# A change to a kernel

A Trainium2 kernel in Tile for eight cores. Each change is traced through the code before it is run; then its result is given, and at the end why.

## The inputs

From the reference program:

~~~python
kernel_name = 'mk_sandwich_d1_jaxref_r8_531cce'
~~~

The reference program's inputs, by name, type and shape, before any split over the cores:

~~~text
L0_attn_x: bfloat16 [4, 1024, 128]
L0_attn_wq: bfloat16 [128, 32]
L0_attn_bq: bfloat16 [32]
L0_attn_wqc: bfloat16 [32, 0]
L0_attn_bqc: bfloat16 [0]
L0_attn_wqr: bfloat16 [128, 128]
L0_attn_bqr: bfloat16 [128]
L0_attn_wkv: bfloat16 [128, 32]
L0_attn_bkv: bfloat16 [32]
L0_attn_wkr: bfloat16 [128, 128]
L0_attn_bkr: bfloat16 [128]
L0_attn_wkc: bfloat16 [32, 0]
L0_attn_bkc: bfloat16 [0]
L0_attn_wv: bfloat16 [32, 128]
L0_attn_bv: bfloat16 [128]
L0_attn_wo: bfloat16 [128, 128]
L0_attn_bo: bfloat16 [128]
L0_ffn_ln_scale: bfloat16 [128]
L0_ffn_ln_bias: bfloat16 [128]
L0_ffn_gate_w: bfloat16 [8, 128]
L0_ffn_Wg: bfloat16 [8, 128, 256]
L0_ffn_Wu: bfloat16 [8, 128, 256]
L0_ffn_Wd: bfloat16 [8, 256, 128]
L0_ffn_sWg: bfloat16 [128, 256]
L0_ffn_sWu: bfloat16 [128, 256]
L0_ffn_sWd: bfloat16 [256, 128]
~~~

## The kernel

This version passes the check below.

~~~python
import math
import numpy as np
import ml_dtypes
import concourse.bass as bass
import concourse.tile as tile
from concourse import mybir
F32 = mybir.dt.float32
BF16 = mybir.dt.bfloat16
ACT = mybir.ActivationFunctionType
ALU = mybir.AluOpType
NE = 8
SCALE = 1.0 / math.sqrt(8.0)
def input_shard_spec():
    return {"L0_attn_x": (("core_a", "core_b"), None, None)}
def _tables():
    inv = 1.0 / 10000.0 ** (np.arange(0, 128, 2, dtype=np.float32) / 128)
    ang = np.arange(1024, dtype=np.float32)[:, None] * inv[None, :]
    emb = np.concatenate([ang, ang], axis=-1)
    cos = np.cos(emb).T.astype(np.float32)
    sin = np.sin(emb).T.astype(np.float32)
    sin[:64] *= -1.0
    cs = np.stack([cos, sin], axis=1)
    own = cs.reshape(128, 2, 4, 2, 2, 64)
    csk = cs.reshape(128, 2, 4, 256)
    csm = np.stack([np.concatenate([csk, own[:, :, :, :, h, :].reshape(128, 2, 4, 128)], axis=3).transpose(0, 2, 1, 3)
                    for h in range(2)])
    i = np.arange(128)[:, None] % 64
    k = np.arange(128)[None, :]
    ml = np.stack([np.where((k - 64 * h >= 1) & (np.minimum(k - 64 * h - 1, 63) == i), -30000.0, 0.0) for h in range(2)])
    mr = (i >= np.arange(64)[None, :]).astype(np.float32)
    dm = np.concatenate([ml, np.stack([mr, mr])], axis=2)
    bf = ml_dtypes.bfloat16
    return csm.astype(bf), dm.astype(bf)
def kernel(tc, ins, outs):
    nc = tc.nc
    out = outs[0]
    g = {k: ins["L0_" + k] for k in (
        "attn_x", "attn_wqr", "attn_bqr", "attn_wkv", "attn_bkv", "attn_wkr", "attn_bkr",
        "attn_wv", "attn_bv", "attn_wo", "attn_bo", "ffn_ln_scale", "ffn_ln_bias",
        "ffn_gate_w", "ffn_Wg", "ffn_Wu", "ffn_Wd", "ffn_sWg", "ffn_sWu", "ffn_sWd")}
    x = g["attn_x"]
    csm_np, dm_np = _tables()
    csm_d = nc.inline_tensor(csm_np, name="csm_tab")
    dm_d = nc.inline_tensor(dm_np, name="dm_tab")
    idb_d = nc.inline_tensor(np.eye(128).astype(ml_dtypes.bfloat16), name="idb_tab")
    idf_d = nc.inline_tensor(np.eye(128).astype(np.float32), name="idf_tab")
    pm = np.zeros((128, 8), np.float32)
    for p in range(128):
        pm[p, (p // 8) % 8] = 1.0
    pm_d = nc.inline_tensor(np.repeat(pm[:, :, None], 128, axis=2).astype(ml_dtypes.bfloat16), name="pm_tab")
    half = nc.sync.partition_id() % 2
    half_pe = nc.tensor.partition_id() % 2
    from contextlib import ExitStack
    with ExitStack() as es:
        cst = es.enter_context(tc.sbuf_pool(name="cst", bufs=1))
        wrk = es.enter_context(tc.sbuf_pool(name="wrk", bufs=2))
        hpool = es.enter_context(tc.sbuf_pool(name="hp", bufs=4))
        ppool = es.enter_context(tc.sbuf_pool(name="pp", bufs=8))
        big = es.enter_context(tc.psum_pool(name="big", bufs=2))
        accp = es.enter_context(tc.psum_pool(name="accp", bufs=1))
        gup = es.enter_context(tc.psum_pool(name="gup", bufs=2))
        sml = es.enter_context(tc.psum_pool(name="sml", bufs=1))
        def T(shape, dt, name):
            return cst.tile(shape, dt, name=name)
        xk = T([128, 8, 128], BF16, "xk")
        xr = x[0].rearrange("(j p) e -> p j e", p=128)
        idb = T([128, 128], BF16, "idb")
        wk = T([128, 192], BF16, "wk")
        wq = T([128, 192], BF16, "wq")
        csm = T([128, 4, 2, 384], BF16, "csm")
        brow = T([128, 4, 192], BF16, "brow")
        oneb = T([128, 256], BF16, "oneb")
        rowb = T([10, 128], BF16, "rowb")
        wkv = T([128, 128], BF16, "wkv")
        wv = T([128, 128], BF16, "wv")
        xo = T([128, 4, 128], BF16, "xo")
        dm = T([128, 192], BF16, "dm")
        pmk = T([128, 8, 128], BF16, "pmk")
        idf = T([128, 128], F32, "idf")
        wob = T([128, 128], BF16, "wob")
        bo1 = T([1, 128], BF16, "bo1")
        vz = T([128, 8, 4, 160], BF16, "vz")
        epsc = T([128, 1], F32, "epsc")
        dum = T([128, 1], F32, "dum")
        nc.vector.memset(epsc[:], 1e-5)
        nc.vector.memset(oneb[:], 1.0)
        nc.gpsimd.memset(brow[:].bitcast(F32), 0.0)
        nc.gpsimd.memset(wkv[:], 0.0)
        nc.gpsimd.memset(wv[:], 0.0)
        dps = gup.tile([128, 512], F32, name="dps", tag="gu")
        for n in range(15):
            nc.tensor.matmul(dps[:, 0:256], lhsT=oneb[:, 0:128], rhs=oneb[:], start=True, stop=True)
        for j in range(8):
            nc.vector.memset(vz[:, j].bitcast(F32), 0.0)
        nc.sync.dma_start(out=xk[:, 0:2, :], in_=xr[:, 0:2, :])
        nc.scalar.activation(dum[:], epsc[:], ACT.Sqrt)
        nc.sync.dma_start(out=xk[:, 2:4, :], in_=xr[:, 2:4, :])
        nc.sync.dma_start(out=wk[:, 0:128], in_=g["attn_wkr"][:, :])
        nc.gpsimd.dma_start(out=brow[0:1, 0, 0:128], in_=g["attn_bkr"][:].unsqueeze(0))
        nc.gpsimd.dma_start(out=brow[0:1, 1, 0:128], in_=g["attn_bqr"][:].unsqueeze(0))
        nc.sync.dma_start(out=wq[:, 0:128], in_=g["attn_wqr"][:, :])
        nc.scalar.dma_start(out=xk[:, 4:8, :], in_=xr[:, 4:8, :])
        nc.scalar.dma_start(out=idb[:], in_=idb_d[:, :])
        nc.gpsimd.dma_start(out=brow[0:1, 2, 0:32], in_=g["attn_bkv"][:].unsqueeze(0))
        nc.gpsimd.dma_start(out=brow[0:1, 3, 0:128], in_=g["attn_bv"][:].unsqueeze(0))
        nc.sync.dma_start(out=csm[:, 0], in_=csm_d[bass.ds(half, 1), :, 0].squeeze(0))
        nc.scalar.dma_start(out=wkv[:, 0:32], in_=g["attn_wkv"][:, :])
        nc.sync.dma_start(out=csm[:, 1], in_=csm_d[bass.ds(half, 1), :, 1].squeeze(0))
        nc.sync.dma_start(out=wv[0:32, :], in_=g["attn_wv"][:, :])
        nc.sync.dma_start(out=pmk[:], in_=pm_d[:, :, :])
        nc.sync.dma_start(out=csm[:, 2:4], in_=csm_d[bass.ds(half, 1), :, 2:4].squeeze(0))
        nc.sync.dma_start(out=dm[:], in_=dm_d[bass.ds(half, 1), :, :].squeeze(0))
        nc.sync.dma_start(out=wob[:], in_=g["attn_wo"][:, :])
        nc.sync.dma_start(out=bo1[:], in_=g["attn_bo"][:].unsqueeze(0))
        nc.sync.dma_start(out=rowb[0:8, :], in_=g["ffn_gate_w"][:, :])
        nc.sync.dma_start(out=rowb[8:9, :], in_=g["ffn_ln_scale"][:].unsqueeze(0))
        nc.sync.dma_start(out=rowb[9:10, :], in_=g["ffn_ln_bias"][:].unsqueeze(0))
        xov = x[0].rearrange("(c a h r) e -> h a r c e", a=2, h=2, r=64)
        for a in range(2):
            nc.sync.dma_start(out=xo[64 * a:64 * a + 64, :, :], in_=xov[bass.ds(half, 1), a].squeeze(0))
        nc.sync.dma_start(out=idf[:], in_=idf_d[:, :])
        WG = T([128, 9, 256], BF16, "WG")
        WU = T([128, 9, 256], BF16, "WU")
        WD = T([128, 9, 2, 128], BF16, "WD")
        nc.sync.dma_start(out=WG[:, 8, :], in_=g["ffn_sWg"][:, :])
        nc.sync.dma_start(out=WU[:, 8, :], in_=g["ffn_sWu"][:, :])
        nc.sync.dma_start(out=WD[:, 8], in_=g["ffn_sWd"][:, :].rearrange("(i p) d -> p i d", p=128))
        nc.sync.dma_start(out=WG[:, 0:8, :], in_=g["ffn_Wg"].rearrange("n e i -> e n i"))
        nc.sync.dma_start(out=WU[:, 0:8, :], in_=g["ffn_Wu"].rearrange("n e i -> e n i"))
        for i in range(2):
            nc.sync.dma_start(out=WD[:, 0:8, i, :], in_=g["ffn_Wd"][:, 128 * i:128 * i + 128, :].rearrange("n p d -> p n d"))
        st = T([128, 8, 6], F32, "st")
        mv = T([128, 8, 2], F32, "mv")
        rs = T([128, 8], F32, "rs")
        sd = T([128, 8], F32, "sd")
        xn = T([128, 8, 128], BF16, "xn")
        xnT = T([128, 8, 128], BF16, "xnT")
        xnv = xnT[:].rearrange("p j (h r) -> p j h r", h=2)
        kq = T([128, 4, 384], BF16, "kq")
        qz = T([128, 8, 512], BF16, "qz")
        ckv = T([128, 1024], BF16, "ckv")
        gelus = []
        def st_stats(s):
            for j in (2 * s, 2 * s + 1):
                nc.vector.bn_stats(st[:, j, :], xk[:, j, :])
            for j in (2 * s, 2 * s + 1):
                nc.vector.bn_aggr(mv[:, j, :], st[:, j, :])
            sl = slice(2 * s, 2 * s + 2)
            nc.scalar.activation(sd[:, sl], mv[:, sl, 1], ACT.Sqrt, bias=epsc[:])
        def st_norm(s):
            sl = slice(2 * s, 2 * s + 2)
            nc.vector.reciprocal(rs[:, sl], sd[:, sl])
            tp = accp.tile([128, 2, 128], BF16, name="tp", tag="acc")
            for i in range(2):
                j = 2 * s + i
                nc.vector.tensor_scalar(xn[:, j, :], xk[:, j, :], mv[:, j, 0:1], rs[:, j:j + 1], ALU.subtract, ALU.mult)
                nc.tensor.transpose(tp[:, i, :], xn[:, j, :], idb[:])
            nc.scalar.copy(xnT[:, sl, :], tp[:])
        def st_mm(s):
            bb = gup.tile([128, 512], F32, name="bb", tag="gu")
            ab = big.tile([128, 2, 512], F32, name="ab", tag="big")
            cv = sml.tile([128, 256], F32, name="cv", tag="sml")
            for (dst, i) in ((bb, 1), (ab, 0)):
                for (w_, n, c0, wd, rhs) in ((wk, 0, 0, 256, xnT[:, 2 * s:2 * s + 2, :]),
                                             (wq, 1, 256, 128, xnv[:, 2 * s:2 * s + 2, bass.ds(half_pe, 1), :])):
                    o = dst[:, c0:c0 + wd] if i else dst[:, 0, c0:c0 + wd]
                    nc.tensor.matmul(o, lhsT=w_[:, 64 * i:64 * i + 128], rhs=rhs, start=True, stop=False)
                    nc.tensor.matmul(o, lhsT=brow[:, n, 64 * i:64 * i + 128], rhs=oneb[:, 0:wd], start=False, stop=True)
            bt = wrk.tile([128, 384], BF16, name="bt")
            t1 = wrk.tile([128, 384], BF16, name="t1")
            t2 = wrk.tile([128, 384], BF16, name="t2")
            nc.scalar.copy(bt[:], bb[:, 0:384])
            nc.gpsimd.tensor_tensor(t2[:], bt[:], csm[:, s, 1, :], ALU.mult)
            nc.vector.tensor_tensor(t1[:], ab[:, 0, 0:384], csm[:, s, 0, :], ALU.mult)
            nc.vector.tensor_add(t1[:], t1[:], t2[:])
            gelus.append(nc.scalar.activation(kq[:, s, :], t1[:], ACT.Gelu))
            nc.vector.tensor_tensor(qz[:, :, 128 * s:128 * s + 128], kq[:, s, 256:384].unsqueeze(1).to_broadcast([128, 8, 128]), pmk[:], ALU.mult)
            nc.tensor.matmul(cv[:], lhsT=wkv[:], rhs=xnT[:, 2 * s:2 * s + 2, :], start=True, stop=False)
            nc.tensor.matmul(cv[:], lhsT=brow[:, 2, 0:128], rhs=oneb[:], start=False, stop=True)
            gelus.append(nc.scalar.activation(ckv[:, 256 * s:256 * s + 256], cv[:], ACT.Gelu))
        def st_v(s):
            vv = accp.tile([128, 2, 128], F32, name="vv", tag="acc")
            for i in range(2):
                j = 2 * s + i
                nc.tensor.matmul(vv[:, i, :], lhsT=ckv[:, 128 * j:128 * j + 128], rhs=wv[:], start=True, stop=True)
            for i in range(2):
                j = 2 * s + i
                nc.scalar.copy(vz[:, j].rearrange("p r (m w) -> p r m w", w=40)[:, :, :, 0:8],
                               vv[:, i, :].rearrange("p (r m d) -> p r m d", r=4, m=4))
        nc.gpsimd.tensor_copy(wk[:, 128:192], wk[:, 0:64])
        nc.gpsimd.tensor_copy(brow[0:1, 0:2, 128:192], brow[0:1, 0:2, 0:64])
        nc.gpsimd.tensor_copy(wq[:, 128:192], wq[:, 0:64])
        st_stats(0)
        st_stats(1)
        st_norm(0)
        st_stats(2)
        st_mm(0)
        st_norm(1)
        st_stats(3)
        st_mm(1)
        st_norm(2)
        st_v(0)
        st_mm(2)
        st_norm(3)
        st_v(1)
        st_mm(3)
        st_v(2)
        st_v(3)
        em = T([128, 4, 32], BF16, "em")
        ones = T([128, 128], F32, "ones")
        mhalf = T([128, 8], F32, "mhalf")
        ebase = T([128, 8], F32, "ebase")
        mr8 = T([128, 4, 8], F32, "mr8")
        nc.gpsimd.memset(em[:], 0.0)
        for m in range(4):
            nc.gpsimd.memset(em[:, m, 8 * m:8 * m + 8], 1.0)
        nc.gpsimd.memset(ones[:], 1.0)
        nc.gpsimd.memset(mhalf[:], -0.5)
        nc.gpsimd.memset(ebase[:], math.e)
        nc.gpsimd.memset(mr8[:], 3.0e38)
        wst = T([128, 6], F32, "wst")
        wmv = T([128, 2], F32, "wmv")
        wo32 = T([128, 128], F32, "wo32")
        bo32 = T([1, 128], F32, "bo32")
        colb = T([128, 10], F32, "colb")
        gws = T([128, 8], F32, "gws")
        gwl = T([128, 8], F32, "gwl")
        gcb = T([128, 8], F32, "gcb")
        bst = T([1, 6], F32, "bst")
        bmv = T([1, 2], F32, "bmv")
        bvc = T([128, 1], F32, "bvc")
        def consts():
            nc.vector.bn_stats(wst[:], wob[:])
            nc.vector.bn_aggr(wmv[:], wst[:])
            nc.vector.tensor_scalar(wo32[:], wob[:], wmv[:, 0:1], None, ALU.subtract)
            nc.vector.bn_stats(bst[:], bo1[:])
            nc.vector.bn_aggr(bmv[:], bst[:])
            nc.vector.tensor_scalar(bo32[:], bo1[:], bmv[:, 0:1], None, ALU.subtract)
            cb_ps = sml.tile([128, 10], BF16, name="cb_ps", tag="sml")
            nc.tensor.transpose(cb_ps[:], rowb[:], idb[0:10, 0:10])
            nc.vector.tensor_copy(colb[:], cb_ps[:])
            bc_ps = sml.tile([128, 1], F32, name="bc_ps", tag="sml")
            nc.tensor.matmul(bc_ps[:], lhsT=brow[:, 3, 0:128], rhs=oneb[:, 0:1], start=True, stop=True)
            nc.vector.tensor_copy(bvc[:], bc_ps[:])
            bw_ps = sml.tile([1, 128], F32, name="bw_ps", tag="sml")
            nc.tensor.matmul(bw_ps[:], lhsT=bvc[:], rhs=wo32[:], start=True, stop=True)
            nc.vector.tensor_add(bo32[:], bo32[:], bw_ps[:])
            nc.vector.tensor_scalar(gws[:], colb[:, 0:8], colb[:, 8:9], None, ALU.mult)
            nc.vector.tensor_scalar(gwl[:], colb[:, 0:8], colb[:, 9:10], None, ALU.mult)
            gc_ps = sml.tile([128, 8], F32, name="gc_ps", tag="sml")
            nc.tensor.matmul(gc_ps[:], lhsT=ones[:], rhs=gwl[:], start=True, stop=True)
            nc.vector.tensor_copy(gcb[:], gc_ps[:])
        yb = [T([128, 128], BF16, f"yb{c}") for c in range(4)]
        ev = [T([128, 8, 128], BF16, f"ev{c}") for c in range(4)]
        cc = es.enter_context(tc.collective(replica_groups=[list(range(8))], shared_outs=[e_[:] for e_ in ev], sems=4))
        ov = out.rearrange("b (c a h r) e -> c a h r b e", a=2, h=2, r=64)
        def share(c):
            inc = cc.remote_dma_broadcast_einops(ev[c][:], yb[c][:], remote_sem=cc.sems[c], repeat="R p f -> S p R f")
            cc.wait_inc(cc.sems[c], inc, acquire=[ev[c][:]])
            for a in range(2):
                for h in range(2):
                    eng = nc.scalar if c == 3 and a == 1 else nc.sync
                    eng.dma_start(out=ov[c, a, h], in_=ev[c][64 * a:64 * a + 64].rearrange("r (b h) e -> r h b e", h=2)[:, h])
        def groups_of(c):
            per_m = [[(m, j, 2 * c if j <= 2 * c else 2 * c + 1, 128 if j <= 2 * c else 64) for j in range(2 * c + 2)] for m in range(4)]
            if c == 0:
                gs = [per_m[0] + per_m[1], per_m[2] + per_m[3]]
            elif c == 1:
                gs = per_m
            elif c == 2:
                gs = []
                for h in range(2):
                    gs += [per_m[2 * h][0:4], per_m[2 * h + 1][0:4], per_m[2 * h][4:6] + per_m[2 * h + 1][4:6]]
            else:
                gs = []
                for m in range(4):
                    gs += [per_m[m][0:4], per_m[m][4:8]]
            res = []
            for gr in gs:
                o, lst = 0, []
                for (m, j, q0, w) in gr:
                    lst.append((m, j, q0, w, o))
                    o += w
                res.append((lst, o))
            return res
        def emit_scores(c, lst, W):
            Ps = []
            for rp in range(2):
                S = big.tile([128, 2, 512], F32, name="S", tag="big")
                P = ppool.tile([128, 2, 512], BF16, name="P")
                for (m, j, q0, w, off) in lst:
                    for i in range(2):
                        pe(nc.tensor.matmul(S[:, i, off:off + w],
                                            lhsT=kq[64 * i:64 * i + 64, j // 2, 128 * (j % 2):128 * (j % 2) + 128],
                                            rhs=qz[64 * i:64 * i + 64, 4 * rp + m, 64 * q0:64 * q0 + w], start=True, stop=(j < 2 * c),
                                            skip_group_check=True))
                    if j >= 2 * c:
                        for i in range(2):
                            pe(nc.tensor.matmul(S[:, i, off:off + 64], lhsT=dm[64 * i:64 * i + 64, 0:128], rhs=dm[64 * i:64 * i + 64, 128:192],
                                                start=False, stop=True, skip_group_check=True))
                ei = nc.scalar.activation(P[:, :, 0:W], S[:, :, 0:W], ACT.Exp, scale=SCALE)
                if c == 0:
                    for gi_ in gelus:
                        tc.add_manual_dep(ei.ins, gi_.ins.name, mybir.DependencyInfo(mybir.DependencyClass.NoSync, mybir.DependencyReason.DATA),
                                          reason="table order")
                Ps.append(P)
                yield Ps
        accs, started = {}, {}
        last_pe = [None]
        NOSYNC = mybir.DependencyInfo(mybir.DependencyClass.NoSync, mybir.DependencyReason.DATA)
        def pe(inst):
            if not state["exps_done"]:
                if last_pe[0] is not None:
                    tc.add_manual_dep(inst.ins, last_pe[0].ins.name, NOSYNC, reason="PE order")
                last_pe[0] = inst
            return inst
        def emit_av(c, lst, Ps, last):
            if c not in accs:
                accs[c] = accp.tile([128, 2, 128], F32, name="acc", tag="acc")
                started[c] = [False] * 4
            acc = accs[c]
            for idx, (m, j, q0, w, off) in enumerate(lst):
                c0 = 64 * (q0 - 2 * c)
                for t in range(2):
                    for r in range(4):
                        lw = vz[:, j, r, 32 * m:32 * m + 32] if t == 0 else em[:, m, :]
                        pe(nc.tensor.matmul(acc[32 * r:32 * r + 32, t, c0:128], lhsT=lw, rhs=Ps[r % 2][:, r // 2, off:off + w],
                                            start=not started[c][r], stop=(last and idx == len(lst) - 1 and t == 1),
                                            skip_group_check=True))
                        started[c][r] = True
        def ln_stats(src, name):
            s6 = wrk.tile([128, 6], F32, name=name + "s6")
            m2 = wrk.tile([128, 2], F32, name=name + "m2")
            v = wrk.tile([128, 1], F32, name=name + "v")
            r_ = wrk.tile([128, 1], F32, name=name + "r")
            nc.vector.bn_stats(s6[:], src)
            nc.vector.bn_aggr(m2[:], s6[:])
            nc.vector.tensor_scalar(v[:], m2[:, 1:2], 1e-5, None, ALU.add)
            nc.gpsimd.tensor_tensor(r_[:], v[:], mhalf[:, 0:1], ALU.pow)
            return m2, r_
        state = {"exps_done": False}
        fs = {}
        def warm(n):
            d = gup.tile([128, 512], F32, name="dps", tag="gu")
            for _ in range(n):
                nc.tensor.matmul(d[:, 0:512], lhsT=qz[:, 0, 0:128], rhs=qz[:, 1, :], start=True, stop=True)
        def chain(c):
            f = fs[c] = {}
            rden = wrk.tile([128, 128], F32, name="rden")
            oT = wrk.tile([128, 128], F32, name="oT")
            if c < 3:
                oa = wrk.tile([128, 2, 128], F32, name="oa")
                nc.vector.tensor_copy(oa[:], accs[c][:])
                yield
            else:
                oa = accs[c]
            nc.vector.reciprocal(rden[:, 0:64], oa[:, 1, 0:64])
            yield
            nc.vector.reciprocal(rden[:, 64:128], oa[:, 1, 64:128])
            nc.vector.tensor_mul(oT[:], oa[:, 0, :], rden[:])
            yield
            a_ps = sml.tile([128, 128], F32, name="a_ps", tag="sml")
            nc.tensor.matmul(a_ps[:], lhsT=oT[:], rhs=wo32[:], start=True, stop=False)
            nc.tensor.matmul(a_ps[:], lhsT=ones[0:1, :], rhs=bo32[:], start=False, stop=True)
            a_sb = wrk.tile([128, 128], F32, name="a_sb")
            nc.scalar.copy(a_sb[:], a_ps[:])
            yield
            m2, r_ = ln_stats(a_sb[:], "a")
            yield
            x1 = f["x1"] = wrk.tile([128, 128], F32, name="x1")
            nc.vector.scalar_tensor_tensor(x1[:], in0=a_sb[:], scalar=r_[:], in1=xo[:, c, :], op0=ALU.mult, op1=ALU.add)
            m1, r1 = ln_stats(x1[:], "b")
            yield
            xf = wrk.tile([128, 128], F32, name="xf")
            nc.vector.tensor_scalar(xf[:], x1[:], m1[:, 0:1], r1[:], ALU.subtract, ALU.mult)
            rv = wrk.tile([128, 1], F32, name="rv")
            r2 = wrk.tile([128, 1], F32, name="r2")
            nc.gpsimd.tensor_tensor(rv[:], r1[:], r1[:], ALU.mult)
            nc.gpsimd.tensor_tensor(rv[:], rv[:], m1[:, 1:2], ALU.mult)
            nc.gpsimd.tensor_scalar(rv[:], rv[:], 1.0, 1e-5, ALU.mult, ALU.add)
            nc.gpsimd.tensor_tensor(r2[:], rv[:], mhalf[:, 0:1], ALU.pow)
            yield
            xfp = sml.tile([128, 128], F32, name="xfp", tag="sml")
            nc.tensor.transpose(xfp[:], xf[:], idf[:])
            xfT = wrk.tile([128, 128], F32, name="xfT")
            xfb = f["xfb"] = wrk.tile([128, 128], BF16, name="xfb")
            nc.vector.tensor_copy(xfT[:], xfp[:])
            if c < 3:
                nc.gpsimd.tensor_copy(xfb[:], xfT[:])
            else:
                nc.scalar.copy(xfb[:], xfp[:])
            yield
            lg = wrk.tile([128, 8], F32, name="lg")
            t8 = wrk.tile([128, 8], F32, name="t8")
            ex = wrk.tile([128, 8], F32, name="ex")
            lg_ps = sml.tile([128, 8], F32, name="lg_ps", tag="sml")
            nc.tensor.matmul(lg_ps[:], lhsT=xfT[:], rhs=gws[:], start=True, stop=True)
            nc.vector.scalar_tensor_tensor(lg[:], in0=lg_ps[:], scalar=r2[:], in1=gcb[:], op0=ALU.mult, op1=ALU.add)
            nc.vector.max(t8[:], lg[:])
            z = wrk.tile([128, 1], F32, name="z")
            if state["exps_done"]:
                nc.vector.tensor_scalar(ex[:], lg[:], t8[:, 0:1], None, ALU.subtract)
                nc.gpsimd.tensor_tensor(ex[:], ebase[:], ex[:], ALU.pow)
                nc.vector.reduce_sum(z[:], ex[:], axis=mybir.AxisListType.X)
            else:
                nmx = wrk.tile([128, 1], F32, name="nmx")
                nc.vector.tensor_scalar(nmx[:], t8[:, 0:1], -1.0, None, ALU.mult)
                nc.scalar.activation(ex[:], lg[:], ACT.Exp, bias=nmx[:], accum_out=z[:])
            nsel = wrk.tile([128, 8], F32, name="nsel")
            w = f["w"] = wrk.tile([128, 8], F32, name="w")
            s2 = wrk.tile([128, 1], F32, name="s2")
            nc.vector.tensor_copy(mr8[:, c, 0:2], t8[:, 0:2])
            nc.vector.match_replace(out=nsel[:], in_to_replace=mr8[:, c, :], in_values=lg[:], imm_value=3.0e38)
            yield
            nc.vector.scalar_tensor_tensor(w[:], in0=nsel[:], scalar=3.0e38, in1=ex[:], op0=ALU.is_equal, op1=ALU.mult)
            nc.vector.reduce_sum(s2[:], w[:], axis=mybir.AxisListType.X)
            nc.vector.scalar_tensor_tensor(s2[:], in0=z[:], scalar=1e-5, in1=s2[:], op0=ALU.mult, op1=ALU.add)
            nc.vector.reciprocal(s2[:], s2[:])
            nc.vector.tensor_scalar(w[:], w[:], s2[:], None, ALU.mult)
            yield
        def experts(c):
            f = fs[c]
            fo = wrk.tile([128, 128], F32, name="fo")
            hs = []
            def down():
                y = (gup if state["exps_done"] else sml).tile([128, 2, 128], F32, name="y", tag="gu" if state["exps_done"] else "sml")
                for n, (e, h1) in enumerate(hs):
                    for i in range(2):
                        pe(nc.tensor.matmul(y[:, n, :], lhsT=h1[:, 128 * i:128 * i + 128], rhs=WD[:, e, i, :], start=(i == 0), stop=(i == 1)))
                for n, (e, h1) in enumerate(hs):
                    if e == 8:
                        nc.vector.tensor_copy(fo[:], y[:, n, :])
                    else:
                        nc.vector.scalar_tensor_tensor(fo[:], in0=y[:, n, :], scalar=f["w"][:, e:e + 1], in1=fo[:], op0=ALU.mult, op1=ALU.add)
                hs.clear()
            todo = [8, 0, 1, 2, 3, 4, 5, 6, 7]
            while todo and not state["exps_done"]:
                e = todo.pop(0)
                if len(hs) == 2:
                    e_, h_ = hs.pop(0)
                    y = sml.tile([128, 128], F32, name="y1", tag="sml")
                    for i in range(2):
                        pe(nc.tensor.matmul(y[:], lhsT=h_[:, 128 * i:128 * i + 128], rhs=WD[:, e_, i, :], start=(i == 0), stop=(i == 1)))
                    if e_ == 8:
                        nc.vector.tensor_copy(fo[:], y[:])
                    else:
                        nc.vector.scalar_tensor_tensor(fo[:], in0=y[:], scalar=f["w"][:, e_:e_ + 1], in1=fo[:], op0=ALU.mult, op1=ALU.add)
                gu = gup.tile([128, 512], F32, name="gu", tag="gu")
                for k_, W_ in ((0, WG), (1, WU)):
                    for i in range(2):
                        pe(nc.tensor.matmul(gu[:, 256 * k_ + 128 * i:256 * k_ + 128 * i + 128], lhsT=W_[:, e, 128 * i:128 * i + 128], rhs=f["xfb"][:],
                                            start=True, stop=True))
                th = hpool.tile([128, 256], BF16, name="th")
                h1 = hpool.tile([128, 256], BF16, name="h1")
                nc.scalar.activation(th[:], gu[:, 0:256], ACT.Tanh, scale=0.5)
                nc.vector.scalar_tensor_tensor(h1[:], in0=th[:], scalar=1.0, in1=gu[:, 0:256], op0=ALU.add, op1=ALU.mult)
                nc.vector.scalar_tensor_tensor(h1[:], in0=h1[:], scalar=0.5, in1=gu[:, 256:512], op0=ALU.mult, op1=ALU.mult)
                hs.append((e, h1))
                yield
            pairs = [todo[i:i + 2] for i in range(0, len(todo), 2)]
            nxt = []
            for pair in pairs:
                gu = big.tile([128, 2, 512], F32, name="gu2", tag="big")
                n2 = len(pair)
                for n, e in enumerate(pair):
                    for k_, W_ in ((0, WG), (1, WU)):
                        for i in range(2):
                            nc.tensor.matmul(gu[:, n, 256 * k_ + 128 * i:256 * k_ + 128 * i + 128], lhsT=W_[:, e, 128 * i:128 * i + 128], rhs=f["xfb"][:],
                                             start=True, stop=True)
                if hs:
                    down()
                hs.extend(nxt)
                th = hpool.tile([128, 2, 256], BF16, name="th2")
                h1 = hpool.tile([128, 2, 256], BF16, name="h2")
                nc.scalar.activation(th[:, 0:n2], gu[:, 0:n2, 0:256], ACT.Silu)
                nc.vector.tensor_mul(h1[:, 0:n2], th[:, 0:n2], gu[:, 0:n2, 256:512])
                nxt = [(e, h1[:, n]) for n, e in enumerate(pair)]
                yield
            if hs:
                down()
            if nxt:
                hs.extend(nxt)
                down()
            m3, r3 = ln_stats(fo[:], "c")
            nc.vector.tensor_scalar(fo[:], fo[:], m3[:, 0:1], r3[:], ALU.subtract, ALU.mult)
            nc.vector.tensor_add(yb[c][:], fo[:], f["x1"][:])
            share(c)
            yield
        def step(q):
            while q:
                try:
                    next(q[0])
                    return True
                except StopIteration:
                    q.pop(0)
            return False
        def ffn_ready(c):
            yield from chain(c)
            eq.append(experts(c))
        cq, eq = [], []
        sets = [(c, lst, W, gi == len(groups_of(c)) - 1) for c in range(4) for gi, (lst, W) in enumerate(groups_of(c))]
        consts()
        avq = []
        def flush_av(u):
            if avq and (u is None or avq[0][0] <= u):
                _, c, lst, Ps, last = avq.pop(0)
                emit_av(c, lst, Ps, last)
                if last:
                    cq.append(ffn_ready(c))
        u = 0
        for (c, lst, W, lastg) in sets:
            for rp, Ps in enumerate(emit_scores(c, lst, W)):
                flush_av(u)
                step(cq)
                step(eq)
                u += 1
            h = (len(lst) + 1) // 2
            avq.append((u + 1, c, lst[:h], Ps, False))
            avq.append((u + 2, c, lst[h:], Ps, lastg))
        while avq:
            flush_av(None)
        state["exps_done"] = True
        while cq:
            step(cq)
        while eq:
            step(eq)
~~~

## The check

Each version is built for the chip and then run in the instruction-level simulator with its race detector on. The run must end, and the outputs must be finite and agree with the reference within bounds. A version can fail by a data race, a semaphore race, a deadlock, NaN or inf, wrong values, a read of memory that it has not written, or a refusal by the build. The simulator fills memory that was never written with NaN and refuses most reads of bytes that still belong to an earlier tile. Tile gives a tile its slot at its first write; tiles of one tag take their slots in the order in which the code first writes them, while other ready work may be reordered; a deadlock over slots is found when the kernel is built.

## Change 1, to the kernel above

~~~diff
--- before.py
+++ after.py
@@ -227,6 +227,7 @@
         gwl = T([128, 8], F32, "gwl")
         gcb = T([128, 8], F32, "gcb")
         bst = T([1, 6], F32, "bst")
+        bob = T([128, 128], F32, "bob")
         bmv = T([1, 2], F32, "bmv")
         bvc = T([128, 1], F32, "bvc")
         def consts():
@@ -245,6 +246,9 @@
             bw_ps = sml.tile([1, 128], F32, name="bw_ps", tag="sml")
             nc.tensor.matmul(bw_ps[:], lhsT=bvc[:], rhs=wo32[:], start=True, stop=True)
             nc.vector.tensor_add(bo32[:], bo32[:], bw_ps[:])
+            bb_ps = sml.tile([128, 128], F32, name="bb_ps", tag="sml")
+            nc.tensor.matmul(bb_ps[:], lhsT=ones[0:1, :], rhs=bo32[:], start=True, stop=True)
+            nc.vector.tensor_copy(bob[:], bb_ps[:])
             nc.vector.tensor_scalar(gws[:], colb[:, 0:8], colb[:, 8:9], None, ALU.mult)
             nc.vector.tensor_scalar(gwl[:], colb[:, 0:8], colb[:, 9:10], None, ALU.mult)
             gc_ps = sml.tile([128, 8], F32, name="gc_ps", tag="sml")
@@ -306,13 +310,7 @@
                 Ps.append(P)
                 yield Ps
         accs, started = {}, {}
-        last_pe = [None]
-        NOSYNC = mybir.DependencyInfo(mybir.DependencyClass.NoSync, mybir.DependencyReason.DATA)
         def pe(inst):
-            if not state["exps_done"]:
-                if last_pe[0] is not None:
-                    tc.add_manual_dep(inst.ins, last_pe[0].ins.name, NOSYNC, reason="PE order")
-                last_pe[0] = inst
             return inst
         def emit_av(c, lst, Ps, last):
             if c not in accs:
@@ -338,189 +336,281 @@
             nc.vector.tensor_scalar(v[:], m2[:, 1:2], 1e-5, None, ALU.add)
             nc.gpsimd.tensor_tensor(r_[:], v[:], mhalf[:, 0:1], ALU.pow)
             return m2, r_
-        state = {"exps_done": False}
         fs = {}
-        def warm(n):
-            d = gup.tile([128, 512], F32, name="dps", tag="gu")
-            for _ in range(n):
-                nc.tensor.matmul(d[:, 0:512], lhsT=qz[:, 0, 0:128], rhs=qz[:, 1, :], start=True, stop=True)
+        work = []
+        finals = []
+        def front(c, src, f):
+            m2, r_ = ln_stats(src, "a")
+            yield
+            x1 = f["x1"] = wrk.tile([128, 128], F32, name="x1")
+            nc.vector.scalar_tensor_tensor(x1[:], in0=src, scalar=r_[:], in1=xo[:, c, :], op0=ALU.mult, op1=ALU.add)
+            m1, r1 = ln_stats(x1[:], "b")
+            yield
+            xf = f["xf"] = wrk.tile([128, 128], F32, name="xf")
+            nc.vector.tensor_scalar(xf[:], x1[:], m1[:, 0:1], r1[:], ALU.subtract, ALU.mult)
+            rv = wrk.tile([128, 1], F32, name="rv")
+            r2 = f["r2"] = wrk.tile([128, 1], F32, name="r2")
+            nc.gpsimd.tensor_tensor(rv[:], r1[:], r1[:], ALU.mult)
+            nc.gpsimd.tensor_tensor(rv[:], rv[:], m1[:, 1:2], ALU.mult)
+            nc.gpsimd.tensor_scalar(rv[:], rv[:], 1.0, 1e-5, ALU.mult, ALU.add)
+            nc.gpsimd.tensor_tensor(r2[:], rv[:], mhalf[:, 0:1], ALU.pow)
+            yield
+        def project(oT):
+            a_ps = sml.tile([128, 128], F32, name="a_ps", tag="sml")
+            nc.tensor.matmul(a_ps[:], lhsT=oT[:], rhs=wo32[:], start=True, stop=True)
+            a_sb = wrk.tile([128, 128], F32, name="a_sb")
+            nc.vector.tensor_add(a_sb[:], a_ps[:], bob[:])
+            return a_sb
+        def logits(c, f):
+            lg = f["lg"] = wrk.tile([128, 8], F32, name="lg")
+            t8 = f["t8"] = wrk.tile([128, 8], F32, name="t8")
+            lg_ps = f["lg_ps"]
+            nc.vector.scalar_tensor_tensor(lg[:], in0=lg_ps[:], scalar=f["r2"][:], in1=gcb[:], op0=ALU.mult, op1=ALU.add)
+            nc.vector.max(t8[:], lg[:])
+        def select(c, f):
+            nsel = f["nsel"] = wrk.tile([128, 8], F32, name="nsel")
+            nc.vector.tensor_copy(mr8[:, c, 0:2], f["t8"][:, 0:2])
+            nc.vector.match_replace(out=nsel[:], in_to_replace=mr8[:, c, :], in_values=f["lg"][:], imm_value=3.0e38)
+        def weights(f, ex, z):
+            w = f["w"] = wrk.tile([128, 8], F32, name="w")
+            s2 = wrk.tile([128, 1], F32, name="s2")
+            nc.vector.scalar_tensor_tensor(w[:], in0=f["nsel"][:], scalar=3.0e38, in1=ex[:], op0=ALU.is_equal, op1=ALU.mult)
+            nc.vector.reduce_sum(s2[:], w[:], axis=mybir.AxisListType.X)
+            nc.vector.scalar_tensor_tensor(s2[:], in0=z[:], scalar=1e-5, in1=s2[:], op0=ALU.mult, op1=ALU.add)
+            nc.vector.reciprocal(s2[:], s2[:])
+            nc.vector.tensor_scalar(w[:], w[:], s2[:], None, ALU.mult)
         def chain(c):
             f = fs[c] = {}
             rden = wrk.tile([128, 128], F32, name="rden")
             oT = wrk.tile([128, 128], F32, name="oT")
-            if c < 3:
-                oa = wrk.tile([128, 2, 128], F32, name="oa")
-                nc.vector.tensor_copy(oa[:], accs[c][:])
-                yield
-            else:
-                oa = accs[c]
+            oa = wrk.tile([128, 2, 128], F32, name="oa")
+            nc.vector.tensor_copy(oa[:], accs[c][:])
+            yield
+            yield
             nc.vector.reciprocal(rden[:, 0:64], oa[:, 1, 0:64])
+            yield
             yield
             nc.vector.reciprocal(rden[:, 64:128], oa[:, 1, 64:128])
             nc.vector.tensor_mul(oT[:], oa[:, 0, :], rden[:])
             yield
-            a_ps = sml.tile([128, 128], F32, name="a_ps", tag="sml")
-            nc.tensor.matmul(a_ps[:], lhsT=oT[:], rhs=wo32[:], start=True, stop=False)
-            nc.tensor.matmul(a_ps[:], lhsT=ones[0:1, :], rhs=bo32[:], start=False, stop=True)
-            a_sb = wrk.tile([128, 128], F32, name="a_sb")
-            nc.scalar.copy(a_sb[:], a_ps[:])
-            yield
-            m2, r_ = ln_stats(a_sb[:], "a")
-            yield
-            x1 = f["x1"] = wrk.tile([128, 128], F32, name="x1")
-            nc.vector.scalar_tensor_tensor(x1[:], in0=a_sb[:], scalar=r_[:], in1=xo[:, c, :], op0=ALU.mult, op1=ALU.add)
-            m1, r1 = ln_stats(x1[:], "b")
-            yield
-            xf = wrk.tile([128, 128], F32, name="xf")
-            nc.vector.tensor_scalar(xf[:], x1[:], m1[:, 0:1], r1[:], ALU.subtract, ALU.mult)
-            rv = wrk.tile([128, 1], F32, name="rv")
-            r2 = wrk.tile([128, 1], F32, name="r2")
-            nc.gpsimd.tensor_tensor(rv[:], r1[:], r1[:], ALU.mult)
-            nc.gpsimd.tensor_tensor(rv[:], rv[:], m1[:, 1:2], ALU.mult)
-            nc.gpsimd.tensor_scalar(rv[:], rv[:], 1.0, 1e-5, ALU.mult, ALU.add)
-            nc.gpsimd.tensor_tensor(r2[:], rv[:], mhalf[:, 0:1], ALU.pow)
+            yield
+            yield
+            a_sb = project(oT)
+            fr = front(c, a_sb[:], f)
+            next(fr)
+            yield
+            yield
+            next(fr)
+            yield
+            yield
+            next(fr)
+            yield
             yield
             xfp = sml.tile([128, 128], F32, name="xfp", tag="sml")
-            nc.tensor.transpose(xfp[:], xf[:], idf[:])
+            nc.tensor.transpose(xfp[:], f["xf"][:], idf[:])
             xfT = wrk.tile([128, 128], F32, name="xfT")
             xfb = f["xfb"] = wrk.tile([128, 128], BF16, name="xfb")
             nc.vector.tensor_copy(xfT[:], xfp[:])
-            if c < 3:
-                nc.gpsimd.tensor_copy(xfb[:], xfT[:])
+            nc.gpsimd.tensor_copy(xfb[:], xfT[:])
+            yield
+            work.extend((c, e) for e in (8, 0, 1, 2, 3, 4, 5, 6, 7))
+            f["fo"] = [wrk.tile([128, 128], F32, name=f"fo{n}") for n in range(2)]
+            f["used"] = [False, False]
+            yield
+            lg_ps = f["lg_ps"] = sml.tile([128, 8], F32, name="lg_ps", tag="sml")
+            nc.tensor.matmul(lg_ps[:], lhsT=xfT[:], rhs=gws[:], start=True, stop=True)
+            logits(c, f)
+            nmx = wrk.tile([128, 1], F32, name="nmx")
+            nc.vector.tensor_scalar(nmx[:], f["t8"][:, 0:1], -1.0, None, ALU.mult)
+            select(c, f)
+            yield
+            ex = wrk.tile([128, 8], F32, name="ex")
+            z = wrk.tile([128, 1], F32, name="z")
+            nc.scalar.activation(ex[:], f["lg"][:], ACT.Exp, bias=nmx[:], accum_out=z[:])
+            yield
+            yield
+            yield
+            weights(f, ex, z)
+            yield
+        def add_y(f, n, e, y):
+            fo, used = f["fo"][n], f["used"]
+            if e == 8:
+                nc.vector.tensor_copy(fo[:], y)
+            elif not used[n]:
+                nc.vector.tensor_scalar(fo[:], y, f["w"][:, e:e + 1], None, ALU.mult)
             else:
-                nc.scalar.copy(xfb[:], xfp[:])
-            yield
-            lg = wrk.tile([128, 8], F32, name="lg")
-            t8 = wrk.tile([128, 8], F32, name="t8")
-            ex = wrk.tile([128, 8], F32, name="ex")
-            lg_ps = sml.tile([128, 8], F32, name="lg_ps", tag="sml")
-            nc.tensor.matmul(lg_ps[:], lhsT=xfT[:], rhs=gws[:], start=True, stop=True)
-            nc.vector.scalar_tensor_tensor(lg[:], in0=lg_ps[:], scalar=r2[:], in1=gcb[:], op0=ALU.mult, op1=ALU.add)
-            nc.vector.max(t8[:], lg[:])
-            z = wrk.tile([128, 1], F32, name="z")
-            if state["exps_done"]:
-                nc.vector.tensor_scalar(ex[:], lg[:], t8[:, 0:1], None, ALU.subtract)
-                nc.gpsimd.tensor_tensor(ex[:], ebase[:], ex[:], ALU.pow)
-                nc.vector.reduce_sum(z[:], ex[:], axis=mybir.AxisListType.X)
-            else:
-                nmx = wrk.tile([128, 1], F32, name="nmx")
-                nc.vector.tensor_scalar(nmx[:], t8[:, 0:1], -1.0, None, ALU.mult)
-                nc.scalar.activation(ex[:], lg[:], ACT.Exp, bias=nmx[:], accum_out=z[:])
-            nsel = wrk.tile([128, 8], F32, name="nsel")
-            w = f["w"] = wrk.tile([128, 8], F32, name="w")
-            s2 = wrk.tile([128, 1], F32, name="s2")
-            nc.vector.tensor_copy(mr8[:, c, 0:2], t8[:, 0:2])
-            nc.vector.match_replace(out=nsel[:], in_to_replace=mr8[:, c, :], in_values=lg[:], imm_value=3.0e38)
-            yield
-            nc.vector.scalar_tensor_tensor(w[:], in0=nsel[:], scalar=3.0e38, in1=ex[:], op0=ALU.is_equal, op1=ALU.mult)
-            nc.vector.reduce_sum(s2[:], w[:], axis=mybir.AxisListType.X)
-            nc.vector.scalar_tensor_tensor(s2[:], in0=z[:], scalar=1e-5, in1=s2[:], op0=ALU.mult, op1=ALU.add)
-            nc.vector.reciprocal(s2[:], s2[:])
-            nc.vector.tensor_scalar(w[:], w[:], s2[:], None, ALU.mult)
-            yield
-        def experts(c):
+                nc.vector.scalar_tensor_tensor(fo[:], in0=y, scalar=f["w"][:, e:e + 1], in1=fo[:], op0=ALU.mult, op1=ALU.add)
+            used[n] = True
+        def down(y, h_, e_):
+            for i in range(2):
+                nc.tensor.matmul(y, lhsT=h_[:, 128 * i:128 * i + 128], rhs=WD[:, e_, i, :], start=(i == 0), stop=(i == 1))
+        def gate_up(o, c, e):
+            for k_, W_ in ((0, WG), (1, WU)):
+                for i in range(2):
+                    nc.tensor.matmul(o[:, 256 * k_ + 128 * i:256 * k_ + 128 * i + 128], lhsT=W_[:, e, 128 * i:128 * i + 128], rhs=fs[c]["xfb"][:],
+                                     start=True, stop=True)
+        def final(c):
             f = fs[c]
-            fo = wrk.tile([128, 128], F32, name="fo")
-            hs = []
-            def down():
-                y = (gup if state["exps_done"] else sml).tile([128, 2, 128], F32, name="y", tag="gu" if state["exps_done"] else "sml")
-                for n, (e, h1) in enumerate(hs):
-                    for i in range(2):
-                        pe(nc.tensor.matmul(y[:, n, :], lhsT=h1[:, 128 * i:128 * i + 128], rhs=WD[:, e, i, :], start=(i == 0), stop=(i == 1)))
-                for n, (e, h1) in enumerate(hs):
-                    if e == 8:
-                        nc.vector.tensor_copy(fo[:], y[:, n, :])
-                    else:
-                        nc.vector.scalar_tensor_tensor(fo[:], in0=y[:, n, :], scalar=f["w"][:, e:e + 1], in1=fo[:], op0=ALU.mult, op1=ALU.add)
-                hs.clear()
-            todo = [8, 0, 1, 2, 3, 4, 5, 6, 7]
-            while todo and not state["exps_done"]:
-                e = todo.pop(0)
-                if len(hs) == 2:
-                    e_, h_ = hs.pop(0)
-                    y = sml.tile([128, 128], F32, name="y1", tag="sml")
-                    for i in range(2):
-                        pe(nc.tensor.matmul(y[:], lhsT=h_[:, 128 * i:128 * i + 128], rhs=WD[:, e_, i, :], start=(i == 0), stop=(i == 1)))
-                    if e_ == 8:
-                        nc.vector.tensor_copy(fo[:], y[:])
-                    else:
-                        nc.vector.scalar_tensor_tensor(fo[:], in0=y[:], scalar=f["w"][:, e_:e_ + 1], in1=fo[:], op0=ALU.mult, op1=ALU.add)
-                gu = gup.tile([128, 512], F32, name="gu", tag="gu")
-                for k_, W_ in ((0, WG), (1, WU)):
-                    for i in range(2):
-                        pe(nc.tensor.matmul(gu[:, 256 * k_ + 128 * i:256 * k_ + 128 * i + 128], lhsT=W_[:, e, 128 * i:128 * i + 128], rhs=f["xfb"][:],
-                                            start=True, stop=True))
-                th = hpool.tile([128, 256], BF16, name="th")
-                h1 = hpool.tile([128, 256], BF16, name="h1")
-                nc.scalar.activation(th[:], gu[:, 0:256], ACT.Tanh, scale=0.5)
-                nc.vector.scalar_tensor_tensor(h1[:], in0=th[:], scalar=1.0, in1=gu[:, 0:256], op0=ALU.add, op1=ALU.mult)
-                nc.vector.scalar_tensor_tensor(h1[:], in0=h1[:], scalar=0.5, in1=gu[:, 256:512], op0=ALU.mult, op1=ALU.mult)
-                hs.append((e, h1))
-                yield
-            pairs = [todo[i:i + 2] for i in range(0, len(todo), 2)]
-            nxt = []
-            for pair in pairs:
-                gu = big.tile([128, 2, 512], F32, name="gu2", tag="big")
-                n2 = len(pair)
-                for n, e in enumerate(pair):
-                    for k_, W_ in ((0, WG), (1, WU)):
-                        for i in range(2):
-                            nc.tensor.matmul(gu[:, n, 256 * k_ + 128 * i:256 * k_ + 128 * i + 128], lhsT=W_[:, e, 128 * i:128 * i + 128], rhs=f["xfb"][:],
-                                             start=True, stop=True)
-                if hs:
-                    down()
-                hs.extend(nxt)
-                th = hpool.tile([128, 2, 256], BF16, name="th2")
-                h1 = hpool.tile([128, 2, 256], BF16, name="h2")
-                nc.scalar.activation(th[:, 0:n2], gu[:, 0:n2, 0:256], ACT.Silu)
-                nc.vector.tensor_mul(h1[:, 0:n2], th[:, 0:n2], gu[:, 0:n2, 256:512])
-                nxt = [(e, h1[:, n]) for n, e in enumerate(pair)]
-                yield
-            if hs:
-                down()
-            if nxt:
-                hs.extend(nxt)
-                down()
+            fo = f["fo"][0]
+            if f["used"][1]:
+                nc.vector.tensor_add(fo[:], fo[:], f["fo"][1][:])
             m3, r3 = ln_stats(fo[:], "c")
+            yield
             nc.vector.tensor_scalar(fo[:], fo[:], m3[:, 0:1], r3[:], ALU.subtract, ALU.mult)
             nc.vector.tensor_add(yb[c][:], fo[:], f["x1"][:])
             share(c)
             yield
+        tq, hq = [], []
+        def unit_experts():
+            new, y = None, None
+            if work:
+                c, e = work.pop(0)
+                gu = gup.tile([128, 512], F32, name="gu", tag="gu")
+                gate_up(gu, c, e)
+                th = hpool.tile([128, 256], BF16, name="th")
+                nc.scalar.activation(th[:], gu[:, 0:256], ACT.Tanh, scale=0.5)
+                new = (c, e, gu, th)
+            if hq:
+                c2, e2, h2 = hq.pop(0)
+                y = sml.tile([128, 128], F32, name="y1", tag="sml")
+                down(y[:], h2, e2)
+            if tq:
+                product()
+            if y is not None:
+                add_y(fs[c2], 0, e2, y[:])
+                if e2 == 7:
+                    finals.append(final(c2))
+            if new:
+                tq.append(new)
+        def product():
+            c1, e1, gu1, th1 = tq.pop(0)
+            h1 = hpool.tile([128, 256], BF16, name="h1")
+            nc.vector.scalar_tensor_tensor(h1[:], in0=th1[:], scalar=1.0, in1=gu1[:, 0:256], op0=ALU.add, op1=ALU.mult)
+            nc.vector.scalar_tensor_tensor(h1[:], in0=h1[:], scalar=0.5, in1=gu1[:, 256:512], op0=ALU.mult, op1=ALU.mult)
+            hq.append((c1, e1, h1))
         def step(q):
             while q:
                 try:
-                    next(q[0])
-                    return True
+                    return next(q[0]) or 0
                 except StopIteration:
                     q.pop(0)
-            return False
-        def ffn_ready(c):
-            yield from chain(c)
-            eq.append(experts(c))
-        cq, eq = [], []
+            return 0
         sets = [(c, lst, W, gi == len(groups_of(c)) - 1) for c in range(4) for gi, (lst, W) in enumerate(groups_of(c))]
         consts()
         avq = []
+        cq = []
         def flush_av(u):
             if avq and (u is None or avq[0][0] <= u):
                 _, c, lst, Ps, last = avq.pop(0)
                 emit_av(c, lst, Ps, last)
-                if last:
-                    cq.append(ffn_ready(c))
-        u = 0
-        for (c, lst, W, lastg) in sets:
-            for rp, Ps in enumerate(emit_scores(c, lst, W)):
-                flush_av(u)
+                if last and c < 3:
+                    cq.append(chain(c))
+        EN = mybir.EngineType
+        with tc.manual_schedule(engines={EN.DVE, EN.PE, EN.Activation, EN.Pool}):
+            u = 0
+            for (c, lst, W, lastg) in sets:
+                for rp, Ps in enumerate(emit_scores(c, lst, W)):
+                    flush_av(u)
+                    step(cq)
+                    step(cq)
+                    unit_experts()
+                    step(finals)
+                    u += 1
+                h = (len(lst) + 1) // 2
+                avq.append((u + 1, c, lst[:h], Ps, False))
+                avq.append((u + 2, c, lst[h:], Ps, lastg))
+            while avq:
+                flush_av(None)
+            while cq:
                 step(cq)
+            def tail_experts(c, items):
+                f = fs[c]
+                pairs = [items[i:i + 2] for i in range(0, len(items), 2)]
+                ys = []
+                def load(pair):
+                    gu = big.tile([128, 2, 512], F32, name="gu2", tag="big")
+                    for n, e in enumerate(pair):
+                        gate_up(gu[:, n], c, e)
+                    th = hpool.tile([128, 2, 256], BF16, name="th2")
+                    nc.scalar.activation(th[:, 0:len(pair)], gu[:, 0:len(pair), 0:256], ACT.Silu)
+                    return pair, gu, th
+                def sums():
+                    for n, e, y in ys.pop(0):
+                        add_y(f, n, e, y)
+                nxt = load(pairs.pop(0)) if pairs else None
+                mine = [h for h in hq if h[0] == c]
+                if mine:
+                    y = gup.tile([128, 2, 128], F32, name="y", tag="gu")
+                    for n, (_, e_, h_) in enumerate(mine):
+                        down(y[:, n, :], h_, e_)
+                    ys.append([(n, e_, y[:, n, :]) for n, (_, e_, h_) in enumerate(mine)])
+                while nxt:
+                    pair, gu, th = nxt
+                    n2 = len(pair)
+                    nxt = load(pairs.pop(0)) if pairs else None
+                    h1 = hpool.tile([128, 2, 256], BF16, name="h2")
+                    nc.vector.tensor_mul(h1[:, 0:n2], th[:, 0:n2], gu[:, 0:n2, 256:512])
+                    y = gup.tile([128, 2, 128], F32, name="y", tag="gu")
+                    for n, e in enumerate(pair):
+                        down(y[:, n, :], h1[:, n], e)
+                    yield
+                    while len(ys) == 1 and "w" not in f:
+                        yield
+                    if ys:
+                        sums()
+                        yield
+                    ys.append([(n, e, y[:, n, :]) for n, e in enumerate(pair)])
+                while "w" not in f:
+                    yield
+                while ys:
+                    sums()
+                yield from final(c)
+            def tail_chain(c, warm):
+                f = fs[c] = {}
+                rden = wrk.tile([128, 128], F32, name="rden")
+                oT = wrk.tile([128, 128], F32, name="oT")
+                oa = accs[c]
+                nc.vector.reciprocal(rden[:, 0:64], oa[:, 1, 0:64])
+                nc.vector.reciprocal(rden[:, 64:128], oa[:, 1, 64:128])
+                nc.vector.tensor_mul(oT[:], oa[:, 0, :], rden[:])
+                warm(3)
+                a_sb = project(oT)
+                for _ in front(c, a_sb[:], f):
+                    yield 1
+                xfp = sml.tile([128, 128], F32, name="xfp", tag="sml")
+                nc.tensor.transpose(xfp[:], f["xf"][:], idf[:])
+                yield 1
+                xfT = wrk.tile([128, 128], F32, name="xfT")
+                xfb = f["xfb"] = wrk.tile([128, 128], BF16, name="xfb")
+                nc.vector.tensor_copy(xfT[:], xfp[:])
+                nc.scalar.copy(xfb[:], xfp[:])
+                f["fo"] = [wrk.tile([128, 128], F32, name=f"fo{n}") for n in range(2)]
+                f["used"] = [False, False]
+                lg_ps = f["lg_ps"] = sml.tile([128, 8], F32, name="lg_ps", tag="sml")
+                nc.tensor.matmul(lg_ps[:], lhsT=xfT[:], rhs=gws[:], start=True, stop=True)
+                eq.append(tail_experts(c, [8, 0, 1, 2, 3, 4, 5, 6, 7]))
+                yield 1
+                logits(c, f)
+                ex = wrk.tile([128, 8], F32, name="ex")
+                z = wrk.tile([128, 1], F32, name="z")
+                nc.vector.tensor_scalar(ex[:], f["lg"][:], f["t8"][:, 0:1], None, ALU.subtract)
+                nc.gpsimd.tensor_tensor(ex[:], ebase[:], ex[:], ALU.pow)
+                select(c, f)
+                yield 2
+                nc.vector.reduce_sum(z[:], ex[:], axis=mybir.AxisListType.X)
+                weights(f, ex, z)
+                yield 0
+            def warm(n):
+                d = gup.tile([128, 512], F32, name="dps", tag="gu")
+                for _ in range(n):
+                    nc.tensor.matmul(d[:, 0:512], lhsT=qz[:, 0, 0:128], rhs=qz[:, 1, :], start=True, stop=True)
+            left = [e for (c_, e) in work]
+            while tq:
+                product()
+            eq = finals + [tail_experts(2, left)]
+            cq = [tail_chain(3, warm)]
+            while cq:
+                for _ in range(step(cq)):
+                    step(eq)
+            while eq:
                 step(eq)
-                u += 1
-            h = (len(lst) + 1) // 2
-            avq.append((u + 1, c, lst[:h], Ps, False))
-            avq.append((u + 2, c, lst[h:], Ps, lastg))
-        while avq:
-            flush_av(None)
-        state["exps_done"] = True
-        while cq:
-            step(cq)
-        while eq:
-            step(eq)
~~~

### Trace

1. The diff in its order.
 - `bob` [128,128] F32 is added in `cst`.
 - `consts` gains `bb_ps` (tag "sml"), a matmul and a copy into `bob`.
 - `pe()` loses its NoSync chain and now only returns its argument.
 - `state` goes; `warm` moves to the tail.
 - `chain` is split into `front`, `project`, `logits`, `select`, `weights`, with many bare `yield`s; `oa` is always copied out of `accs[c]`.
 - `experts` is replaced by `unit_experts`, `product`, `add_y`, `down`, `gate_up`, `final` and the lists `work`, `tq`, `hq`, `finals`.
 - The main loop runs inside `tc.manual_schedule(engines={EN.DVE, EN.PE, EN.Activation, EN.Pool})`, with two `step(cq)`, one `unit_experts()` and one `step(finals)` per unit.
 - `tail_chain` and `tail_experts` replace the old draining loops. Tags touched: "acc" (1 slot), "sml" (1), "gu" (2), "big" (2), the `wrk` tags (2), the `hpool` tags (4).

2. Is `bob` right and legal? `ones[0:1, :]` against `bo32[:]` gives each of 128 rows the bias, after `nc.vector.tensor_add(bo32[:], bo32[:], bw_ps[:])`. `bb_ps` is 512 bytes per partition, within one bank, and is evacuated by `nc.vector.tensor_copy(bob[:], bb_ps[:])` before `gc_ps` takes the "sml" slot. In `project`, `tensor_add(a_sb[:], a_ps[:], bob[:])` has one PSUM input, and the PSUM page of the Trainium skill allows VectorE at most one. Closed by that line.

3. The unit clock. Groups per c are 2, 4, 6, 8, each with two `rp` trips. So c=0 takes u=0..3, c=1 u=4..11, c=2 u=12..23, c=3 u=24..39. After each group `avq` receives entries due at u+1 and u+2, and `flush_av(u)` pops at most one per unit. For c=0, entries are (3),(4),(5),(6 last). For c=1 they are (7)..(13),(14 last). For c=2 they start at (15). So `cq.append(chain(c))` happens at u=6 for c=0, u=14 for c=1 and u=26 for c=2.

4. The calls of `chain`. Call 1 copies `oa`; 2 is empty; 3 the first reciprocal; 4 empty; 5 the second reciprocal and `oT`; 6 and 7 empty; 8 `project` and the "a" statistics; 9 empty; 10 `x1`; 11 empty; 12 `xf`; 13 empty; 14 the transpose; 15 `work.extend`; 16 logits and select; 17 `ex`; 18 and 19 empty; 20 `weights`. That is 20 calls at two per unit. `chain(0)` starts at u=6, reaches call 15 at u=13, and makes call 20 as the second call of u=15. `step` always serves `q[0]`, so `chain(1)`, queued at u=14, first runs at u=16, when call 21 raises StopIteration.

5. Is `f["w"]` present when `add_y` needs it? Expert 8 is gated at u=13, multiplied at u=14 and summed at u=15 by a plain copy. Expert 0 is summed at u=16; `weights` was set at u=15. The key exists; closed by call 20 preceding u=16.

6. Does the "acc" slot turn over in time? `accp` has `bufs=1`, and `emit_av` takes a new tile at the first group of each c. From c=0 to c=1: `oa` copy at u=6 (call 1, after the flush in the same unit), first write of acc(1) at u=7. The reader precedes the writer; good.
 From c=1 to c=2: acc(1)'s last matmuls are emitted at u=14. At u=15 `flush_av` pops the entry due at 15, and `emit_av(2, ...)` makes the new tile and writes it with `start=not started[c][r]`. The only reader of acc(1), `nc.vector.tensor_copy(oa[:], accs[c][:])` in `chain(1)`, is emitted at u=16. So the first write of acc(2) comes in code order before the read that frees its slot.

7. Is that only a stall of PE, or a cycle? It is a stall if DVE can reach the u=16 copy without new PE work. DVE's stream at u=15, after the flush: `weights` of chain(0), then `unit_experts`. In it `hq` holds expert 8 (put there by `product()` at u=14), so `y = sml.tile(...)` is made and `down(y[:], h2, e2)` goes out on PE. That is behind the acc(2) matmuls of the same unit in PE's code order. Then `product()` for expert 0, whose `gu` was written at u=14, and then `add_y(fs[c2], 0, e2, y[:])`, which for e == 8 is `nc.vector.tensor_copy(fo[:], y)`.
 DVE therefore waits for `down` on PE. PE waits at the acc(2) matmul for the slot. The slot waits for the `oa` copy, which stands after `add_y` on DVE. With both engines listed in `manual_schedule`, each keeps the code's order, so the circle closes: acc(2) matmul → `oa` copy → `add_y` → `down` → acc(2) matmul. In the earlier code DVE was free to be reordered and `cq.append` had one chain step per unit served in another arrangement; here the printed context fixes the order.

8. Could chain(1) have been started earlier? Not as the code stands: `return next(q[0]) or 0` serves the head alone. Could the expert work be absent at u=15? `work.extend` ran in call 15 at u=13, before that unit's `unit_experts()`, so expert 8 is on schedule. The cycle stands without relying on timing.

9. From c=2 to c=3: `chain(1)` uses u=16..25, `chain(2)` is queued at u=26 and runs call 1 in that unit, after StopIteration; acc(3) is first written at u=27. That turn would be sound.

10. The `wrk` tags. x1(2) is written at call 10 of chain(2), u=30, while `final(0)` begins at u=23 (expert 7 gated at u=21) and finishes at u=24. x1(3) comes after u=39, and `final(1)` ends at u=34. Two slots suffice.

11. "sml" and "gu" in the units: `y1` is read by `add_y` before any other "sml" tile is made; gu(u) reuses the slot of gu(u-2), whose `product` was emitted at u-1. No cycle from either.

12. The tail was examined more briefly: `while len(ys) == 1 and "w" not in f: yield` defers sums until `weights`, and `tail_chain` does set `w`. It is not reached if the schedule already jams.

13. Weighing. The inversion at u=15/16 on the one-slot tag "acc" holds on every schedule that keeps code order on PE and DVE. The text of `manual_schedule` is not printed, which leaves some doubt about how strictly it orders; its argument names exactly these engines. No wrong operand or unwritten read was found ahead of it. The forecast is a deadlock over the "acc" slot, found when the kernel is built.

Verdict before the run: it deadlocks (chance of passing: 8 in 100).

### Result

The version deadlocked.

~~~text
concourse.bass_interp.DeadlockException: Deadlock detected!
Tile acc_950 (needed by I-951, InstMatmult from kernel.py::325) is waiting for a slot of tag 'acc' (without tag= or offset=, a tile's tag is its name) of pool 'accp' (bufs=1); all of that tag's slots are held by acc_645.
If the tiles on a line above must be live at the same time, raise bufs= for their tag or give some of them another tag.
Core 0, ins I-952, InstMatmult from kernel.py::325 deadlocked waiting for instruction I-951, InstMatmult from kernel.py::325 to start in instruction I-952
Core 0, ins I-953, InstMatmult from kernel.py::325 deadlocked waiting for instruction I-951, InstMatmult from kernel.py::325 to start in instruction I-953
Core 0, ins I-955, InstMatmult from kernel.py::325 deadlocked waiting for instruction I-952, InstMatmult from kernels/tile_own_f
~~~

## Trying a fix

Steps 6 and 7 found this fault: acc_950 is acc(2), wanted by I-951 in `emit_av`; acc_645 is acc(1), holding the sole slot of `accp`. The message is cut after I-955. The repair emits each `oa` copy at its last AV group, whatever chain heads `cq`.

~~~diff
--- before.py
+++ after.py
@@ -388,4 +388,5 @@
             yield
             yield
+            yield
             nc.vector.reciprocal(rden[:, 0:64], oa[:, 1, 0:64])
             yield
@@ -506,4 +507,5 @@
                 if last and c < 3:
                     cq.append(chain(c))
+                    next(cq[-1])
         EN = mybir.EngineType
         with tc.manual_schedule(engines={EN.DVE, EN.PE, EN.Activation, EN.Pool}):
~~~

The copy of acc(1) now stands at u=14, ahead of acc(2)'s first write at u=15. The added `yield` leaves every later chain call in its old unit, so `weights` still precedes expert 0's sum. Recounting "sml", "gu", "big" and the `wrk` tags through the tail shows each last reader before the reuse of its slot. The risk left is a hidden fault in the collective or in the manually ordered tail, which the deadlock kept from running. Chance of passing: 80 in 100.

The patched version passed the check.

The run confirms that the build and the simulator accept the patched version, tail included; it was not run on a chip. The patch cures the fault for the check: each copy for c < 3 is emitted right after its tile's last matmul. In the fixed order of DVE the copy now stands ahead of that unit's chain and expert work. The added `yield` only keeps the later calls in their units; no run tested either hunk alone.

## Why change 1 failed

The deciding rule is one slot with code order: with PE and DVE each held to a fixed order, the read that frees the slot must not wait, directly or through earlier work on its own engine, for work that stands behind the next tile's first write. Here the `oa` copy stood behind `add_y` on DVE, `add_y` needed `down`, and `down` stood behind acc(2)'s first matmul on PE. This comes from the code and the message. A read emitted after the next tile's first write is by itself only a stall when the two are on different engines.

The kernel before the change also has the copy at u=16 and the write at u=15. There `experts(0)` joins `eq` only after `chain(0)` ends, at u=16, and its first step comes after the copy. So nothing emitted on DVE ahead of the copy needs PE work behind that write. Nor is DVE under a manual schedule.

On a chip. The build stops while the instructions are being ordered, so no program exists and nothing reaches a chip.

The trace in hindsight. Steps 6 and 7 decided it, and both hold. Step 7 says the earlier code ran "in another arrangement" without showing that its copy also falls at u=16; the later expert start already leaves only a stall there, even in code order. Step 7 rested on the unprinted text of `manual_schedule`, as step 13 admits; the result supports that reading. Step 12 left the tail barely examined; the patched version keeps that tail and passes.

To carry over. When engines are put under a fixed order, check for each tag, counting its slots, that the last access of the tile to be replaced does not depend, through data or through its engine's order, on work behind the new tile's first write. Emitting that access before the write, as the patch does, is a simple way to ensure it, though not the only one. A read inside a queued generator may be held back by the generator ahead of it.
